# Pacing of the GpSimd indirect row gathers and scatters against expert-block progress in a two-group MoE, attention, MoE kernel

A Trainium2 kernel in raw Bass, reviewed for correctness before it was run.

## The reference

~~~python
import numpy as np
import jax
import jax.numpy as jnp
def _softmax(x, axis=-1):
    return jax.nn.softmax(x, axis=axis)
def _gelu(x):
    return jax.nn.gelu(x, approximate=True)
def _silu(x):
    return jax.nn.silu(x)
def _sigmoid(x):
    return jax.nn.sigmoid(x)
def _layernorm(x, axis=-1, eps=1e-05):
    m = jnp.mean(x, axis=axis, keepdims=True)
    v = jnp.var(x, axis=axis, keepdims=True)
    return (x - m) / jnp.sqrt(v + eps)
def _scatter_add(tgt, idx, src, axis=0):
    return tgt.at[idx].add(src)
def _segment_sum(src, seg, n):
    return jax.ops.segment_sum(src, seg, n)
kernel_name = 'mk_macaron_d1_jaxref_r8_60652c'
def setup_inputs(seed: int=0):
    np.random.seed(seed)
    _w = jnp.asarray
    def _L0_attn_setup():
        import jax, jax.numpy as jnp
        import numpy as np
        B, S, D = (4, 256, 128)
        key = jax.random.key(seed)
        k1, k2, k3, k4 = jax.random.split(key, 4)
        x = jax.random.normal(k1, (B, S, D), dtype=jnp.float32)
        Qw = jax.random.normal(k2, (D, D), dtype=jnp.float32) / 40
        Kw = jax.random.normal(k3, (D, D), dtype=jnp.float32) / 40
        Vw = jax.random.normal(k4, (D, D), dtype=jnp.float32) / 40
        return {'x': x, 'Qw': Qw, 'Kw': Kw, 'Vw': Vw}
    _L0_attn_in = _L0_attn_setup()
    def _L0_ffn_setup():
        import jax, jax.numpy as jnp
        import numpy as np
        B, S, D, H, E = (2, 256, 128, 512, 8)
        key = jax.random.key(seed)
        k0, k1, k2, k3 = jax.random.split(key, 4)
        x = jax.random.normal(k0, (B, S, D), dtype=jnp.float32)
        router_w = jax.random.normal(k1, (E, D), dtype=jnp.float32) * 0.02
        w1 = jax.random.normal(k2, (E, D, H), dtype=jnp.float32) * 0.02
        w2 = jax.random.normal(k3, (E, H, D), dtype=jnp.float32) * 0.02
        return {'x': x, 'router_w': router_w, 'w1': w1, 'w2': w2}
    _L0_ffn_in = _L0_ffn_setup()
    _d = {'L0_attn_x': _L0_attn_in['x'], 'L0_attn_Qw': _L0_attn_in['Qw'], 'L0_attn_Kw': _L0_attn_in['Kw'], 'L0_attn_Vw': _L0_attn_in['Vw'], 'L0_ffn_router_w': _L0_ffn_in['router_w'], 'L0_ffn_w1': _L0_ffn_in['w1'], 'L0_ffn_w2': _L0_ffn_in['w2']}
    _x0 = _d['L0_attn_x']
    _d['L0_attn_x'] = jax.random.normal(jax.random.fold_in(jax.random.key(seed), 1), (4, 512, 128), dtype=_x0.dtype)
    del _x0
    return _d
def reference(L0_attn_x, L0_attn_Qw, L0_attn_Kw, L0_attn_Vw, L0_ffn_router_w, L0_ffn_w1, L0_ffn_w2):
    def _L0_attn_ref(x, Qw, Kw, Vw):
        import jax, jax.numpy as jnp
        import numpy as np
        B, S, D = (4, 256, 128)
        Q = x @ Qw
        K = x @ Kw
        V = x @ Vw
        d = x.shape[-1]
        S_len = x.shape[-2]
        mask = jnp.where(jnp.tril(jnp.ones((S_len, S_len), dtype=x.dtype)) == 0, -jnp.inf, 0.0).astype(x.dtype)
        scores = jnp.einsum('bqd,bkd->bqk', Q, K) / jnp.sqrt(jnp.asarray(d, x.dtype))
        scores = scores + mask
        attn = jax.nn.softmax(scores, axis=-1)
        return jnp.einsum('bqk,bkd->bqd', attn, V)
    def _L0_ffn_ref(x, router_w, w1, w2):
        import jax, jax.numpy as jnp
        import numpy as np
        B, S, D, H, E = (2, 256, 128, 512, 8)
        b, s, d = x.shape
        e = router_w.shape[0]
        xf = x.reshape(-1, d)
        probs = jax.nn.softmax(xf @ router_w.T, axis=-1)
        topv, topi = jax.lax.top_k(probs, 2)
        topv = topv / (topv.sum(axis=-1, keepdims=True) + 1e-09)
        cw = (jax.nn.one_hot(topi, e, dtype=xf.dtype) * topv[..., None]).sum(axis=1)
        h = jax.nn.gelu(jnp.einsum('td,edh->teh', xf, w1), approximate=False)
        y = jnp.einsum('teh,ehd->ted', h, w2)
        out = jnp.einsum('te,ted->td', cw, y)
        return out.reshape(b, s, d)
    x = L0_attn_x
    x = x + 0.5 * _L0_ffn_ref(_layernorm(x, axis=-1), L0_ffn_router_w, L0_ffn_w1, L0_ffn_w2)
    x = x + _L0_attn_ref(_layernorm(x, axis=-1), L0_attn_Qw, L0_attn_Kw, L0_attn_Vw)
    x = x + 0.5 * _L0_ffn_ref(_layernorm(x, axis=-1), L0_ffn_router_w, L0_ffn_w1, L0_ffn_w2)
    return x
_drawn_inputs = setup_inputs
def setup_inputs(seed=0):
    import zlib
    import numpy as np
    out = dict(_drawn_inputs(seed))
    spreads = {}
    factors = {'L0_attn_Qw': 8.0, 'L0_attn_Kw': 8.0}
    for name, (base, spread) in spreads.items():
        noise = np.random.default_rng([zlib.crc32(name.encode()), seed]).standard_normal(out[name].shape)
        drawn = base * np.exp(spread * noise) if base else spread * noise
        out[name] = jnp.asarray(drawn.astype(out[name].dtype))
    for name, factor in factors.items():
        out[name] = (out[name] * factor).astype(out[name].dtype)
    return out
~~~

## The kernel before

This version passed the check below.

Parts that the change does not touch are left out, as marked.

~~~python
from contextlib import ExitStack
from itertools import chain
import concourse.bass as bass
from concourse import mybir
F32 = mybir.dt.float32
BF16 = mybir.dt.bfloat16
F16 = mybir.dt.float16
I32 = mybir.dt.int32
ALU = mybir.AluOpType
ACT = mybir.ActivationFunctionType
AX = mybir.AxisListType.X
P = 128
D = 128
H = 512
E = 8
TOP = 2
BATCH, SEQ = 4, 512
TILES = BATCH * SEQ // P
GROUPS = 2
GT = TILES // GROUPS
HALF = GT // 2
HC = H // P
MAX_BLOCKS = (GT * P * TOP + (P - 1) * E) // P
LAG = 4
UNROLL = 4
HEAD = LAG + UNROLL + (MAX_BLOCKS - LAG - UNROLL) % UNROLL
MIDDLE = LAG + (MAX_BLOCKS - LAG) % UNROLL
LONG_HEAD = HEAD + 2 * UNROLL
BLOCKS = GROUPS * MAX_BLOCKS
FILL_PARTS = 4
LN_EPS = 1e-5
TOPK_EPS = 1e-9
SCORE_SCALE = float(D) ** -0.5
MASKED = -3.0e38
RSQRT_MAGIC = float(0x5F3759DF)
NEWTON_STEPS = 3
def macaron(nc, x, q_w, k_w, v_w, router_w, w1, w2, out):
    with ExitStack() as ctx:
        def sb(name, shape, dt=F32):
            return ctx.enter_context(nc.sbuf_tensor(name, shape, dt))
        def sem(name):
            return ctx.enter_context(nc.semaphore(name))
        slots_in = nc.dram_tensor("slots_in", (MAX_BLOCKS * P, D), F32).ap()
        xn_rows = [nc.dram_tensor(f"xn_rows{g}", (GT * P, D), F32).ap() for g in range(GROUPS)]
        slots_out = [nc.dram_tensor(f"slots_out{g}", (MAX_BLOCKS * P, D), F32).ap() for g in range(GROUPS)]
        ROWS = TOP * GT * P
        final_rows = nc.dram_tensor("final_rows", (ROWS + MAX_BLOCKS * P, D), F32).ap()
        numbered_slots = nc.dram_tensor("numbered_slots", (MAX_BLOCKS * P, D + 1), F32).ap()
# ... lines 49 to 58 left out
        block_no = sb("block_no", [1, MAX_BLOCKS, E - 1])
        col_no, any_block_no = sb("col_no", [P, P]), sb("any_block_no", [P, MAX_BLOCKS])
        token_row = sb("token_row", [P, TOP, GT])
        numbered = sb("numbered", [P, MAX_BLOCKS, D + 1])
        xs = sb("xs", [P, TILES, D])
        xn_numbered = [sb(f"xn_numbered{k}", [P, GT, D + 1]) for k in range(TOP)]
        xn = [sb("xn0", [P, GT, D]), xn_numbered[0][:, :, 0:D]]
        stats = [sb(f"stats{g}", [P, GT, 6]) for g in range(GROUPS)]
        moments = sb("moments", [P, TILES, 2])
        var_eps, rstd, newton = sb("var_eps", [P, TILES]), sb("rstd", [P, TILES]), sb("newton", [P, TILES])
        half_bits = sb("half_bits", [P, TILES], I32)
        neg_mean = sb("neg_mean", [P, TILES])
        centred = [sb(f"centred{h}", [P, HALF, D]) for h in range(2)]
        xa = [sb(f"xa{g}", [P, GT, D]) for g in range(GROUPS)]
        nT = [sb(f"nT{g}", [P, 2, HALF * P]) for g in range(GROUPS)]
        logit, shifted, expd = sb("logit", [P, GT, E]), sb("shifted", [P, GT, E]), sb("expd", [P, GT, E])
        key, logit2, work = sb("key", [P, GT, E]), sb("logit2", [P, GT, E]), sb("work", [P, GT, E])
        pick1, pick2 = sb("pick1", [P, GT, E]), sb("pick2", [P, GT, E])
        picked16 = sb("picked16", [P, GT, E], BF16)
        top, best = sb("top", [P, GT]), sb("best", [P, GT])
        prob1, prob2, den = sb("prob1", [P, GT]), sb("prob2", [P, GT]), sb("den", [P, GT])
        gate = [sb(f"gate{g}", [P, TOP, GT]) for g in range(GROUPS)]
        over = sb("over", [P, E, GT])
        n_blocks, last_block, first_block = sb("n_blocks", [P, E]), sb("last_block", [P, E]), sb("first_block", [P, E])
        slot = sb("slot", [P, GT, E])
        slot_f = sb("slot_f", [P, TOP, GT])
        slot_of = [sb(f"slot_of{g}", [P, TOP, GT], I32) for g in range(GROUPS)]
        slot_row, slot_block = sb("slot_row", [P, TOP, GT], I32), sb("slot_block", [P, TOP, GT], I32)
        in_block = sb("in_block", [P, TOP * GT, MAX_BLOCKS])
        block_rows16 = sb("block_rows16", [P, TOP * GT, MAX_BLOCKS], F16)
        at_row16 = sb("at_row16", [P, TOP * GT, P], F16)
        row_in = [sb(f"row_in{g}", [P, MAX_BLOCKS], I32) for g in range(GROUPS)]
        past = sb("past", [1, MAX_BLOCKS, E - 1])
        expert_f = sb("expert_f", [1, MAX_BLOCKS])
        expert_at = sb("expert_at", [1, BLOCKS], I32)
        xb_numbered = [sb(f"xb_numbered{k}", [P, D + 1]) for k in range(UNROLL)]
        xb = [a[:, 0:D] for a in xb_numbered]
        xb_first = sb("xb_first", [P, MAX_BLOCKS, D])
        row_of = sb("row_of", [P, MAX_BLOCKS], I32)
        xT = [sb(f"xT{k}", [P, P]) for k in range(UNROLL)]
        w1_block = [sb(f"w1_block{k}", [P, H]) for k in range(UNROLL)]
        act = [sb(f"act{k}", [P, H]) for k in range(UNROLL)]
        yb = [sb(f"yb{k}", [P, D]) for k in range(UNROLL)]
        y_rows = [sb(f"y_rows{g}", [P, GT, TOP, D]) for g in range(GROUPS)]
        QT = [sb(f"QT{h}", [P, SEQ]) for h in range(2)]
        V = [sb(f"V{h}", [P, HALF, D]) for h in range(2)]
        probs = [[sb(f"probs{h}{k}", [P, SEQ]) for k in range(2)] for h in range(2)]
        probs_T = [sb(f"probs_T{h}", [P, SEQ]) for h in range(2)]
        neg_max = sb("neg_max", [P, TILES])
        row_sum, row_inv = sb("row_sum", [P, TILES]), sb("row_inv", [P, TILES])
        bank = [ctx.enter_context(nc.psum_tensor(f"bank{k}", [P, 512], F32)) for k in range(8)]
        xT_ps, h_ps, y_ps = bank[0:2], bank[2:4], bank[4:6]
        router_ps, route_ps = bank[6], bank[7]
        logit_ps, rank_ps = route_ps[:, 0:GT * E], route_ps[:, GT * E:2 * GT * E]
        count_ps = route_ps[:, 2 * GT * E:2 * GT * E + E]
        row_ps = route_ps[:, 2 * GT * E + 2 * E:2 * GT * E + 2 * E + MAX_BLOCKS]
        q_ps, v_ps = bank[4:6], bank[2:4]
        UNIT_BANKS = 6
        qw_kw_T_ps, qk_w_ps = bank[6][:, 0:2 * D], bank[6][:, 2 * D:3 * D]
        x_in = [[sem(f"x_in{g}{h}") for h in range(2)] for g in range(GROUPS)]
        router_in, attn_w_in, w1_in, w2_in = sem("router_in"), sem("attn_w_in"), sem("w1_in"), sem("w2_in")
        ident_set, consts = sem("ident_set"), sem("consts")
        slots_filled = sem("slots_filled")
        neg_mean_ready, centred_ready, rstd_ready = sem("neg_mean_ready"), sem("centred_ready"), sem("rstd_ready")
        xn_ready = sem("xn_ready")
        xn_stored = [sem(f"xn_stored{g}") for g in range(GROUPS)]
        one_hots, rows_written, rows_known = sem("one_hots"), sem("rows_written"), sem("rows_known")
        router_T_ps, router_T_sb = sem("router_T_ps"), sem("router_T_sb")
        dve_step = sem("dve_step")
        normed, nT_written, nT_copied = sem("normed"), sem("nT_written"), sem("nT_copied")
        logits_ready = sem("logits_ready")
        shifted_ready, expd_ready = sem("shifted_ready"), sem("expd_ready")
        picked_ready, ranked = sem("picked_ready"), sem("ranked")
        slotted, routed = sem("slotted"), sem("routed")
        numbered_set, slots_numbered = sem("numbered_set"), sem("slots_numbered")
        second_copied, row_known = sem("second_copied"), sem("row_known")
        final_stored = [sem(f"final_stored{k}") for k in range(UNROLL)]
        final_loaded = [sem(f"final_loaded{q}") for q in range(GT // 2)]
        scattered = [sem(f"scattered{g}") for g in range(GROUPS)]
        gathered = [[sem(f"gathered{g}_{t}") for t in range(GT)] for g in range(GROUPS)]
        x_fetched = [sem(f"x_fetched{k}") for k in range(UNROLL)]
        x_loaded = [sem(f"x_loaded{k}") for k in range(UNROLL)]
        y_stored = [sem(f"y_stored{k}") for k in range(UNROLL)]
        xT_ready, xT_copied = sem("xT_ready"), sem("xT_copied")
        w1_copied = sem("w1_copied")
        h_ready, act_ready = sem("h_ready"), sem("act_ready")
        y_ready, y_copied = sem("y_ready"), sem("y_copied")
        def pair(name):
            return [sem(f"{name}{h}") for h in range(2)]
        w_turned, w_T_copied, qk_w_written, qk_w_copied = (
            sem("w_turned"), sem("w_T_copied"), sem("qk_w_written"), sem("qk_w_copied"))
        q_written, v_written = pair("q_written"), pair("v_written")
        q_copied, v_copied = pair("q_copied"), pair("v_copied")
        scored, bias_ready, exped = pair("scored"), pair("bias_ready"), pair("exped")
        pT_written, pT_copied = pair("pT_written"), pair("pT_copied")
        o_written, attended = pair("o_written"), pair("attended")
        counted = sem("counted")
        combined, out_stored = sem("combined"), sem("out_stored")
        block = ctx.enter_context(nc.Block())
        NORM_OF_ROUTE = [0, 1, 3, 5]
        NORM_OF_ATTEND = [2, 4]
        CENTRED = [NORM_OF_ROUTE[0], NORM_OF_ROUTE[2]]
        NORMS_IN_ORDER = [NORM_OF_ROUTE[1], NORM_OF_ATTEND[0], NORM_OF_ATTEND[1], NORM_OF_ROUTE[3]]
        NT_BANKS = {NORM_OF_ROUTE[0]: (0, 1), NORM_OF_ROUTE[1]: (6, 6), NORM_OF_ROUTE[2]: (6, 2),
                    NORM_OF_ROUTE[3]: (6, 6), NORM_OF_ATTEND[0]: (6, 3), NORM_OF_ATTEND[1]: (6, 3)}
        def nT_ps(n, h):
            return bank[NT_BANKS[n][h]]
        def unit_ps(i, h):
            return bank[(2 * i + h) % UNIT_BANKS]
        def group_of_norm(n):
            return NORM_OF_ROUTE.index(n) % GROUPS if n in NORM_OF_ROUTE else NORM_OF_ATTEND.index(n)
        TRANSPOSES_BESIDE = 1
        LOGITS_BESIDE = 4
        RANKS_BESIDE = 7
        FIRST_TRANSPOSES_BESIDE = 0, 2
        COPIES_BESIDE = 1, 3
        FIRST_LOGITS_BESIDE = 4
        FIRST_RANKS_BESIDE = 9
        FIRST_ROWS_BESIDE = 15
        FIRST_FILL = 20
        TURN_W_BESIDE, QK_W_BESIDE = 17, 19
        FIRST_PIECES = (0, 1, 5, 6, 7, 10, 11, 12, 13, 14, 15, 16)
        FIRST_COMBINES = (36, 39, 42, 44)
        FIRST_NORM = 45
        RSTD_OF_ROWS = {0: 1, 2: 4}
        FINAL_PACE = 5
        LAST_GROUP = 2 * BLOCKS - MAX_BLOCKS
        ALONE = 0
        def nth(c, i):
            return c + UNROLL * i
        def uses(c, i):
            return c // UNROLL + 1 + i
        def run_steps(eng, m, step, table=None, head=HEAD, middle=MIDDLE, beside=None, at_switch=None):
            base = m * BLOCKS
            def steps(first, n, i):
                more = []
                if table:
                    regs, lag = table
                    b0, b1 = max(first - lag, 0), min(first + n - lag, BLOCKS)
                    offsets = regs[:max(b1 - b0, 0)]
                    if offsets:
                        eng.load(offsets, expert_at[0:1, bass.ds(b0 + UNROLL * i, b1 - b0)])
                    more = [{b: eng.snap(reg, min_val=0, max_val=(E - 1) * H)
                             for b, reg in zip(range(b0, b1), offsets)}]
                for s in range(first, first + n):
                    last = s - BLOCKS if first >= BLOCKS else -1
                    step([L for L in range(LAG + 1) if last < L <= s], base + s, s, i, *more)
                    if beside and i is ALONE:
                        beside(s)
            def alone(first, end):
                for s in range(first, end, UNROLL):
                    steps(s, min(UNROLL, end - s), ALONE)
            def loop(first, end):
                if first < end:
                    with eng.Fori(0, (end - first) // UNROLL) as i:
                        steps(first, UNROLL, i)
            alone(0, head)
            loop(head, MAX_BLOCKS)
            if at_switch:
                at_switch()
            alone(MAX_BLOCKS, MAX_BLOCKS + middle)
            loop(MAX_BLOCKS + middle, BLOCKS)
            alone(BLOCKS, BLOCKS + LAG)
        @block.sync
        def _(sp):
            x_tiles = x.rearrange("b (t p) d -> p (b t) d", p=P)
            for g in range(GROUPS):
                for h in range(2):
                    t0 = g * GT + h * HALF
                    sp.dma_start(xs[:, t0:t0 + HALF, :], x_tiles[:, t0:t0 + HALF, :]).then_inc(x_in[g][h], 16)
                if g == 0:
                    sp.dma_start(router_rows[:], router_w).then_inc(router_in, 16)
            for e in range(0, E, 2):
                sp.dma_start(w1_sb[:, e * H:(e + 2) * H].rearrange("d (e h) -> d e h", h=H),
                             w1[e:e + 2].rearrange("e d h -> d e h")).then_inc(w1_in, 16)
            for e in range(0, E, 2):
                sp.dma_start(w2_sb[:, e * H:(e + 2) * H].rearrange("p (e c d) -> p e c d", c=HC, d=D),
                             w2[e:e + 2].rearrange("e (c p) d -> p e c d", p=P)).then_inc(w2_in, 16)
            for dst, src in ((qw, q_w), (kw, k_w), (vw, v_w)):
                sp.dma_start(dst[:], src).then_inc(attn_w_in, 16)
            sp.wait_ge(normed, GT)
            sp.dma_start(xn_rows[1].rearrange("(p t) d -> p t d", p=P), xn[1]).then_inc(xn_stored[1], 16)
            def load(g, b, c, i):
                k = c % UNROLL
                last = c >= LAST_GROUP
                if c >= LAST_GROUP + UNROLL:
                    sp.wait_ge(row_known, c - LAST_GROUP + UNROLL * i - UNROLL + 1)
                elif c >= UNROLL:
                    sp.wait_ge(xT_ready, nth(c, i) - UNROLL + 1)
                here, source = (xb_numbered[k], numbered_slots) if last else (xb[k], slots_in)
                sp.dma_start(here[:], source[bass.ds(b * P, P), :]).then_inc(x_loaded[k], 16)
            def store(g, b, c, i):
                k = c % UNROLL
                sp.wait_ge(y_copied, nth(c, i) + 1)
                sp.dma_start(slots_out[g][bass.ds(b * P, P), :], yb[k][:]).then_inc(y_stored[k], 16)
            def fill_part(n):
                q = n % FILL_PARTS
                if n < FILL_PARTS:
                    flat = slots_in.rearrange("(p n) d -> p (n d)", p=P)
                    part = slice(q * MAX_BLOCKS * D // FILL_PARTS, (q + 1) * MAX_BLOCKS * D // FILL_PARTS)
                    if n == 0:
                        sp.wait_ge(w1_in, 16 * E // 2)
                    sp.dma_start(flat[:, part], w1_sb[:, part]).then_inc(slots_filled, 16)
                else:
                    if q == 0:
                        sp.wait_ge(numbered_set, TOP + 2)
                    first, end = q * MAX_BLOCKS // FILL_PARTS, (q + 1) * MAX_BLOCKS // FILL_PARTS
                    table = numbered_slots.rearrange("(p n) d -> p n d", p=P)
                    sp.dma_start(table[:, first:end, :], numbered[:, first:end, :]).then_inc(slots_numbered, 16)
            def first_expert_phase():
                for s in range(BLOCKS + LAG):
                    b = s - LAG
                    if b >= 0:
                        store(b // MAX_BLOCKS, b % MAX_BLOCKS, b, ALONE)
                    if s >= FIRST_FILL and s - FIRST_FILL < 2 * FILL_PARTS:
                        fill_part(s - FIRST_FILL)
            def last_expert_phase():
                base = BLOCKS
                def step(s, i):
                    for b, move in ((s + UNROLL, load), (s - LAG, store)):
                        if move is store and b >= MAX_BLOCKS:
                            continue
                        if 0 <= b < BLOCKS:
                            g = b // MAX_BLOCKS
                            move(g, b - g * MAX_BLOCKS + UNROLL * i, base + b, i)
                def steps(first, end):
                    for s in range(first, end):
                        step(s, ALONE)
                def loop(first, end):
                    with sp.Fori(0, (end - first) // UNROLL) as i:
                        for j in range(UNROLL):
                            step(first + j, i)
                sp.wait_ge(scattered[0], 16 * TOP * GT)
                for b in range(UNROLL):
                    load(0, b, base + b, ALONE)
                steps(0, HEAD)
                loop(HEAD, MAX_BLOCKS - UNROLL)
                sp.wait_ge(scattered[1], 16 * TOP * GT)
                steps(MAX_BLOCKS - UNROLL, MAX_BLOCKS + MIDDLE)
                loop(MAX_BLOCKS + MIDDLE, BLOCKS - UNROLL)
                steps(BLOCKS - UNROLL, BLOCKS + LAG)
            first_expert_phase()
            last_expert_phase()
            o_tiles = out.rearrange("b (t p) d -> p (b t) d", p=P)
            def store_out(t):
                sp.wait_ge(combined, TILES + t + 2)
                sp.dma_start(o_tiles[:, t:t + 2, :], xs[:, t:t + 2, :]).then_inc(out_stored, 16)
            for t in range(0, GT, 2):
                store_out(t)
            for k in range(UNROLL):
                stored = len([b for b in range(MAX_BLOCKS) if b % UNROLL == k])
                sp.wait_ge(final_stored[k], 16 * stored)
            final_tiles = final_rows[0:ROWS, :].rearrange("(p n) d -> p (n d)", p=P)
            for q in range(GT // 2):
                t = slice(2 * q, 2 * q + 2)
                part = slice(2 * q * TOP * D, 2 * (q + 1) * TOP * D)
                sp.dma_start(y_rows[1][:, t].rearrange("p t k d -> p (t k d)"),
                             final_tiles[:, part]).then_inc(final_loaded[q], 16)
            for t in range(GT, TILES, 2):
                store_out(t)
            sp.wait_ge(out_stored, 16 * TILES // 2)
        @block.gpsimd
        def _(pool):
            pool.memset(ident[:], 0.0).then_inc(ident_set, 1)
            pool.memset(ident16[:], 0.0).then_inc(consts, 1)
            pool.memset(before16[:], 1.0).then_inc(consts, 1)
            pool.memset(ones16[:], 1.0).then_inc(consts, 1)
            pool.memset(causal16[:], 0.0).then_inc(consts, 1)
            pool.wait_ge(ident_set, 1)
            pool.affine_select(out=ident[:], in_=ident[:], compare_op=ALU.not_equal, fill=1.0, base=0,
                               pattern=[[-1, P]], channel_multiplier=1).then_inc(ident_set, 1)
            pool.wait_ge(consts, 4)
            pool.affine_select(out=ident16[:], in_=ident16[:], compare_op=ALU.not_equal, fill=1.0, base=0,
                               pattern=[[-1, P]], channel_multiplier=1).then_inc(consts, 1)
            pool.affine_select(out=before16[:], in_=before16[:], compare_op=ALU.is_gt, fill=0.0, base=0,
                               pattern=[[1, P]], channel_multiplier=-1).then_inc(consts, 1)
            pool.affine_select(out=causal16[:], in_=causal16[:], compare_op=ALU.is_ge, fill=MASKED, base=0,
                               pattern=[[-1, P]], channel_multiplier=1).then_inc(consts, 1)
            pool.iota(rev_e[:], [[-1, E]], base=E, channel_multiplier=0,
                      allow_small_or_imprecise_dtypes=True).then_inc(consts, 1)
            pool.iota(block_floor[:], [[0, E], [P, GT]], base=0, channel_multiplier=0,
                      allow_small_or_imprecise_dtypes=True).then_inc(consts, 1)
            pool.iota(any_block_no[:], [[1, MAX_BLOCKS]], base=0, channel_multiplier=0,
                      allow_small_or_imprecise_dtypes=True).then_inc(consts, 1)
            pool.iota(col_no[:], [[1, P]], base=0, channel_multiplier=0,
                      allow_small_or_imprecise_dtypes=True).then_inc(consts, 1)
            pool.iota(token_row[:], [[0, TOP], [1, GT]], base=0, channel_multiplier=GT,
                      allow_small_or_imprecise_dtypes=True).then_inc(consts, 1)
            pool.iota(block_no[:], [[1, MAX_BLOCKS], [0, E - 1]], base=0, channel_multiplier=0,
                      allow_small_or_imprecise_dtypes=True).then_inc(consts, 1)
            for k in range(TOP):
                pool.iota(xn_numbered[k][:, :, D], [[TOP, GT]], base=k, channel_multiplier=TOP * GT,
                          allow_small_or_imprecise_dtypes=True).then_inc(numbered_set, 1)
            pool.iota(numbered[:, :, D], [[1, MAX_BLOCKS]], base=ROWS, channel_multiplier=MAX_BLOCKS,
                      allow_small_or_imprecise_dtypes=True).then_inc(numbered_set, 1)
            def normalise_rows(r):
                g = r % GROUPS
                if r == 2:
                    pool.wait_ge(xn_stored[0], 16)
                pool.wait_ge(rstd_ready, RSTD_OF_ROWS[r])
                for t in range(GT):
                    n = g * GT + t
                    pool.tensor_scalar(xn[g][:, t, :], xs[:, n, :], moments[:, n, 0:1], rstd[:, n:n + 1],
                                       ALU.subtract, ALU.mult).then_inc(xn_ready, 1)
            def gather_in(g):
                pool.wait_ge(xn_stored[g], 16)
                pool.wait_ge(rows_known, g + 1)
                for b in range(MAX_BLOCKS):
                    c = g * MAX_BLOCKS + b
                    if c >= UNROLL:
                        pool.wait_ge(x_fetched[c % UNROLL], 16 * (c // UNROLL))
                    if g:
                        pool.wait_ge(xT_ready, b + 1)
                    pool.indirect_dma_start(
                        xb_first[:, b, :], None, xn_rows[g],
                        bass.IndirectOffsetOnAxis(ap=row_in[g][:, b:b + 1], axis=0)).then_inc(x_fetched[c % UNROLL], 16)
            def scatter(r):
                g = r % GROUPS
                pool.wait_ge(slotted, r + 1)
                for t in range(GT):
                    for k in range(TOP):
                        here, rows = slots_in, xn[g][:, t, :]
                        if r == 3:
                            here, rows = numbered_slots, xn_numbered[k][:, t, :]
                        pool.indirect_dma_start(
                            here, bass.IndirectOffsetOnAxis(ap=slot_of[g][:, k, t:t + 1], axis=0),
                            rows, None).then_inc(scattered[g], 16)
            def gather(p):
                g = p % GROUPS
                for k in range(UNROLL):
                    done = len([G for G in range((p + 1) * MAX_BLOCKS) if G % UNROLL == k])
                    pool.wait_ge(y_stored[k], 16 * done)
                for t in range(GT):
                    for k in range(TOP):
                        pool.indirect_dma_start(
                            y_rows[g][:, t, k, :], None, slots_out[g],
                            bass.IndirectOffsetOnAxis(ap=slot_of[g][:, k, t:t + 1], axis=0)
                        ).then_inc(gathered[g][t], 16)
                        yield
            def store_final(b):
                G = BLOCKS + MAX_BLOCKS + b
                pool.wait_ge(row_known, b + 1)
                pool.wait_ge(y_copied, G + 1)
                pool.indirect_dma_start(
                    final_rows, bass.IndirectOffsetOnAxis(ap=row_of[:, b:b + 1], axis=0),
                    yb[G % UNROLL][:], None).then_inc(final_stored[b % UNROLL], 16)
            normalise_rows(0)
            gather_in(0)
            gather_in(1)
            for p in range(GROUPS):
                for _ in gather(p):
                    pass
            normalise_rows(2)
            pool.wait_ge(xn_ready, 2 * GT)
            pool.wait_ge(slots_filled, 16 * FILL_PARTS)
            scatter(2)
            pool.wait_ge(slots_numbered, 16 * FILL_PARTS)
            pool.wait_ge(second_copied, GT // 2)
            scatter(3)
            returning = gather(2)
            assert len([b for b in range(MAX_BLOCKS) if b % FINAL_PACE]) >= TOP * GT
            for b in range(MAX_BLOCKS):
                store_final(b)
                if b % FINAL_PACE:
                    next(returning, None)
        @block.scalar
        def _(sc):
            def copy_nT(n, h):
                g, idx = group_of_norm(n), 2 * n + h
                sc.wait_ge(nT_written, idx + 1)
                nc.scalar.copy(nT[g][:, h, :], nT_ps(n, h)[:]).then_inc(nT_copied, 1)
            def centre(r, h):
                sc.wait_ge(neg_mean_ready, r + h + 1)
                if r:
                    sc.wait_ge(nT_written, h + 1)
                for t in range(HALF):
                    n = (r % GROUPS) * GT + h * HALF + t
                    nc.scalar.activation(centred[h][:, t, :], xs[:, n, :], ACT.Identity,
                                         bias=neg_mean[:, n:n + 1]).then_inc(centred_ready, 1)
            def exp_logits(r):
                sc.wait_ge(shifted_ready, r + 1)
                nc.scalar.activation(expd[:], shifted[:], ACT.Exp).then_inc(expd_ready, 1)
            offset_regs = [sc.alloc_register(f"offset_act{n}") for n in range(UNROLL)]
            def expert_step(stages, c, s, i, offset):
                if 1 in stages:
                    G, k = nth(c - 1, i), (c - 1) % UNROLL
                    if c - 1 >= UNROLL:
                        sc.wait_ge(h_ready, G - UNROLL + 1)
                    nc.scalar.copy(w1_block[k][:], w1_sb[:, bass.ds(offset[s - 1], H)]).then_inc(w1_copied, 1)
                if 2 in stages:
                    G, k = nth(c - 2, i), (c - 2) % UNROLL
                    sc.wait_ge(h_ready, G + 1)
                    if c - 2 >= UNROLL:
                        sc.wait_ge(y_ready, G - UNROLL + 1)
                    nc.scalar.activation(act[k][:], h_ps[(c - 2) % 2][:], ACT.Gelu).then_inc(act_ready, 1)
            def expert_phase(m, **beside):
                sc.wait_ge(routed, GROUPS * m + 1)
                run_steps(sc, m, expert_step, table=(offset_regs, 1),
                          at_switch=lambda: sc.wait_ge(routed, GROUPS * (m + 1)), **beside)
            def project(a):
                for h in range(2):
                    sc.wait_ge(q_written[h], a + 1)
                    nc.scalar.copy(QT[h][:], q_ps[h][:]).then_inc(q_copied[h], 1)
            def attend(a):
                def soften(i, h):
                    n, t, w = HALF * a + i, GT * a + HALF * h + i, (i + 1) * P
                    sc.wait_ge(bias_ready[h], n + 1)
                    if n >= 2:
                        sc.wait_ge(pT_written[h], n - 1)
                    nc.scalar.activation(probs[h][n % 2][:, 0:w], unit_ps(i, h)[:, 0:w], ACT.Exp,
                                         bias=neg_max[:, t:t + 1],
                                         accum_out=row_sum[:, t:t + 1]).then_inc(exped[h], 1)
                def copy_pT(i, h):
                    n, w = HALF * a + i, (i + 1) * P
                    sc.wait_ge(pT_written[h], n + 1)
                    if n:
                        sc.wait_ge(o_written[h], n)
                    nc.scalar.copy(probs_T[h][:, 0:w], unit_ps(i, h)[:, 0:w]).then_inc(pT_copied[h], 1)
                units = [(i, h) for i in range(HALF) for h in range(2)]
                soften(*units[0])
                soften(*units[1])
                for u in range(GT):
                    if u + 2 < GT:
                        soften(*units[u + 2])
                    copy_pT(*units[u])
            def copy_both(n):
                copy_nT(n, 0)
                copy_nT(n, 1)
            sc.wait_ge(router_T_ps, 1)
            nc.scalar.copy(router_T[:], router_ps[:, 0:E]).then_inc(router_T_sb, 1)
            for h in range(2):
                centre(0, h)
                copy_nT(NORM_OF_ROUTE[0], h)
            sc.wait_ge(xn_ready, GT)
            sc.dma_start(xn_rows[0].rearrange("(p t) d -> p t d", p=P), xn[0][:]).then_inc(xn_stored[0], 16)
            exp_logits(0)
            sc.wait_ge(w1_in, 16 * E // 2)
            nc.scalar.copy(numbered[:, :, 0:D], w1_sb[:, 0:MAX_BLOCKS * D].rearrange("p (n d) -> p n d", d=D)
                           ).then_inc(numbered_set, 1)
            def copy_beside(s):
                if s in COPIES_BESIDE:
# ... lines 500 to 525 left out
        def _(dve):
# ... lines 527 to 676 left out
            def expert_step(stages, c, s, i):
                m = (c - s) // BLOCKS
                if 0 in stages:
                    G, k = nth(c, i), c % UNROLL
                    dve.wait_ge(xT_ready, G + 1)
                    if c >= UNROLL:
                        dve.wait_ge(h_ready, G - UNROLL + 1)
                    v.tensor_copy(xT[k][:], xT_ps[c % 2][:, 0:P]).then_inc(xT_copied, 1)
                    b = s - MAX_BLOCKS
                    if m == 1 and b >= 0:
                        v.tensor_copy(row_of[:, b:b + 1], xb_numbered[k][:, D:D + 1]).then_inc(row_known, 1)
                if LAG in stages:
# ... lines 689 to 691 left out
                    b = s - LAG - MAX_BLOCKS
                    if m == 1 and b >= UNROLL:
                        dve.wait_ge(final_stored[b % UNROLL], 16 * (b // UNROLL + i))
                    elif c3 >= UNROLL:
# ... lines 696 to 801 left out
            def beside_last(s):
                q, r = divmod(s - (MAX_BLOCKS + LAG - 2) - 2 * FINAL_PACE, FINAL_PACE)
                if s < MAX_BLOCKS:
                    next(pieces, None)
                elif 0 <= q < GT // 2 and r == 0:
                    combine(2, pair_of(q))
                    combined_pairs.append(q)
# ... lines 809 to 815 left out
        def _(pe):
            offset_regs = [pe.alloc_register(f"offset_pe{n}") for n in range(UNROLL)]
            def transpose_normed(n, h):
                g, idx = group_of_norm(n), 2 * n + h
                if idx >= 2:
                    pe.wait_ge(nT_copied, idx - 1)
                if h and NT_BANKS[n][0] == NT_BANKS[n][1]:
                    pe.wait_ge(nT_copied, idx)
                if n == NORM_OF_ATTEND[1] and not h:
                    pe.wait_ge(nT_copied, idx - 1)
                for t in range(HALF):
# ... lines 827 to 865 left out
            def expert_phase(m, **beside):
                def step(stages, c, s, i, offset):
                    if 0 in stages:
                        G, k = nth(c, i), c % 2
                        tokens = xb[c % UNROLL][:] if m else xb_first[:, s % MAX_BLOCKS, :]
                        if m:
                            pe.wait_ge(x_loaded[c % UNROLL], 16 * uses(c - BLOCKS, i))
                        else:
                            pe.wait_ge(x_fetched[c % UNROLL], 16 * uses(c, i))
                        if c >= 2:
                            pe.wait_ge(xT_copied, G - 1)
                        nc.tensor.transpose(xT_ps[k][:, 0:P], tokens, ident[:]).then_inc(xT_ready, 1)
                    if 2 in stages:
                        c2 = c - 2
# ... lines 880 to 982 left out
            expert_phase(0, head=MAX_BLOCKS, middle=MAX_BLOCKS, beside=route_second)
            pe.wait_ge(y_copied, BLOCKS)
            pe.wait_ge(qk_w_copied, 1)
            transpose_both(NORM_OF_ATTEND[0])
# ... lines 987 to 1008 left out
_INS = ['L0_attn_x', 'L0_attn_Qw', 'L0_attn_Kw', 'L0_attn_Vw', 'L0_ffn_router_w', 'L0_ffn_w1', 'L0_ffn_w2']
def kernel(**inputs):
# ... lines 1011 to 1016 left out
    for name in _INS:
        a = _np.ascontiguousarray(inputs[name])
        arrays[f"in_{name}"] = a
        args.append(nc.dram_tensor(f"in_{name}", a.shape, _mybir.dt.from_np(a.dtype), kind="ExternalInput").ap())
    out = nc.dram_tensor("out", inputs['L0_attn_x'].shape, _mybir.dt.float32, kind="ExternalOutput").ap()
# ... lines 1022 to 1025 left out
~~~

## The change

The change issues the Pool engine's indirect DMAs in bursts instead of as early as the buffers allow. In `gather_in`, each fifth block's row fetch waits until the tensor engine's transposes are within a few blocks of it. In `scatter(3)`, the rows of later token tiles are held until the last expert phase has reached set blocks. Data, addresses and all existing waits stay as they were; the aim is to spread descriptor generation and DMA traffic over the expert phases.

~~~diff
--- before.py
+++ after.py
@@ -175,13 +175,15 @@
         FIRST_LOGITS_BESIDE = 4
         FIRST_RANKS_BESIDE = 9
         FIRST_ROWS_BESIDE = 15
         FIRST_FILL = 20
+        BURST, BURST_LEAD = 5, 3
         TURN_W_BESIDE, QK_W_BESIDE = 17, 19
         FIRST_PIECES = (0, 1, 5, 6, 7, 10, 11, 12, 13, 14, 15, 16)
         FIRST_COMBINES = (36, 39, 42, 44)
         FIRST_NORM = 45
         RSTD_OF_ROWS = {0: 1, 2: 4}
+        LAST_BURSTS = {2: 12, 4: 15, 6: 18}
         FINAL_PACE = 5
         LAST_GROUP = 2 * BLOCKS - MAX_BLOCKS
         ALONE = 0
         def nth(c, i):
@@ -366,8 +368,10 @@
                 for b in range(MAX_BLOCKS):
                     c = g * MAX_BLOCKS + b
                     if c >= UNROLL:
                         pool.wait_ge(x_fetched[c % UNROLL], 16 * (c // UNROLL))
+                    if b % BURST == 0 and c >= BURST:
+                        pool.wait_ge(xT_ready, c - BURST_LEAD)
                     if g:
                         pool.wait_ge(xT_ready, b + 1)
                     pool.indirect_dma_start(
                         xb_first[:, b, :], None, xn_rows[g],
@@ -375,8 +379,10 @@
             def scatter(r):
                 g = r % GROUPS
                 pool.wait_ge(slotted, r + 1)
                 for t in range(GT):
+                    if r == 3 and t in LAST_BURSTS:
+                        pool.wait_ge(xT_ready, BLOCKS + LAST_BURSTS[t])
                     for k in range(TOP):
                         here, rows = slots_in, xn[g][:, t, :]
                         if r == 3:
                             here, rows = numbered_slots, xn_numbered[k][:, t, :]
~~~

## The check

The check is the build for the chip, then a run in the instruction-level simulator with its race detector on. The run must end, and the outputs must be finite and agree with the reference within bounds. The ways it can end:

A. it passes
B. a data race: two accesses to the same memory (SBUF, PSUM or DRAM) that nothing orders, a PSUM bank conflict among them
C. a semaphore race: a wait that different increments can meet, or an increment or clear that is not ordered with a wait and can change what the wait sees
D. deadlock or hang: instructions wait on each other for ever, whether the build finds the cycle, the simulator stops, or the run times out
E. NaN or inf turns up in an output or on the way
F. wrong values: finite, but they differ from the reference by more than the check allows
G. a read of memory that was never written or still holds another tile's data, or an access out of bounds
H. the build refuses the kernel: no space, an operand or instruction that the hardware rules do not allow, or a check of the builder such as low-precision accumulation
I. the chip stops the program with an error

## The review, before the run

Sizes: GT = 8, MAX_BLOCKS = 23, BLOCKS = 46, LAG = UNROLL = 4, HEAD = 11, MIDDLE = 7.

**What the diff can break.** It only adds `wait_ge` calls on Pool. No address, shape, dtype or increment changes, so numerics, layout and bounds stay as in the passing version. Extra waits cannot unorder accesses that were ordered. `xT_ready` is raised only by PE's block transposes in the code shown, one at a time and in order, so a larger threshold adds no semaphore ambiguity. What remains is whether each threshold can be reached while Pool is stopped at it.

**`gather_in(0)`.** Waits fall at c = 5, 10, 15, 20 for `xT_ready` ≥ 2, 7, 12, 17. Five or more blocks are already issued each time, and PE needs only blocks 0..16 for the last. The routing of group 1 beside these steps uses DVE, ACT, PE and the SP store of `xn[1]`, none of it behind Pool's gathers. Safe.

**`gather_in(1)`, early bursts.** c = 23, 28, 33, 38 wait for 20, 25, 30, 35. `rows_known` ≥ 2 comes from the pieces up to step 16. The existing `pool.wait_ge(xT_ready, b + 1)` still protects the reuse of `xb_first`. Safe.

**`gather_in(1)`, last burst.** At b = 20, c = 43, Pool waits for `xT_ready` ≥ 40, meaning blocks 0..39 are transposed. Before the change, the largest `xT_ready` wait in this function was 23.

Pool's program order is `gather_in(0)`, `gather_in(1)`, then `gather(p)` for p = 0 and 1. So `gather(0)`, the only producer of `gathered[0][t]` at this stage, now sits behind `xT_ready` ≥ 40.

The consumer is DVE. `FIRST_COMBINES = (36, 39, 42, 44)` gives four steps for the four tile pairs of group 0, ahead of `FIRST_NORM = 45`. The body is left out, but the combine must read `y_rows[0]` and so must wait on `gathered[0]`. The visible analogue is `combine(2, pair_of(q))` in `beside_last`.

`run_steps` calls `beside(s)` after `step(...)`. When DVE stops in the combine beside step 36, it has copied blocks 0..36, so `xT_copied` = 37.

PE waits `pe.wait_ge(xT_copied, G - 1)` before each transpose:
- Block 38 needs 37 and can pass, which makes `xT_ready` at most 39.
- Block 39 needs 38, which is DVE's step 37.

The cycle is:
- Pool at c = 43 waits for `xT_ready` 40.
- PE at block 39 waits for `xT_copied` 38.
- DVE beside step 36 waits for `gathered[0][0]`.
- That gather is queued on Pool behind c = 43.

It misses by one count. Each engine is an in-order stream joined to the others only by semaphores (the Trainium skill, "Trainium Architecture — The Big Picture"), so nothing can step around it. `x_fetched` and the stores do not help, since blocks up to 42 are already in SBUF.

**`scatter(3)`.** t = 2, 4, 6 wait for 58, 61, 64. The value 64 means blocks b = 0..17 of the last phase's first group, which depend on `scattered[0]` only.
- SP's `sp.wait_ge(scattered[1], ...)` comes after its steps up to 18, so loads up to block 22 and stores up to block 14 are already issued.
- `yb` reuse first needs the store of block 15 at DVE step 23, after PE's step 17.

These waits are reachable.

**Least trust:** `pool.wait_ge(xT_ready, c - BURST_LEAD)` at c = 43, against the combine at step 36. The remaining doubt is that the first-phase combine body is not shown.

Chances: A 15%, B 1%, C 2%, D 79%, E 0.5%, F 1%, G 0.5%, H 0.5%, I 0.5%.

Forecast: D

## The result

The version deadlocked.

~~~text
DeadlockException: Deadlock detected!
simulate(): machine quiescent with 14 timeline(s) still parked — deadlock:
  core 0 I-147: parked on SemWait { wait: SyncWait { sync_type: semaphore, id: 181, ant_name: Some("y_copied"), wait_mode: sem_ge_imm, wait_value: Some(34), wait_reg: None }, receive_overhead_ns: 0 }
  core 0 I-1543: parked on SemWait { wait: SyncWait { sync_type: semaphore, id: 178, ant_name: Some("h_ready"), wait_mode: sem_ge_imm, wait_value: Some(38), wait_reg: None }, receive_overhead_ns: 4 }
  core 0 I-2658: parked on SemWait { wait: SyncWait { sync_type: semaphore, id: 147, ant_name: Some("gathered0_0"), wait_mode: sem_ge_imm, wait_value: Some(32), wait_reg: None }, receive_overhead_ns: 7 }
  core 0 I-2660: parked on DeviceAcquire { device: Engine { engine: DVE, component: WAIT_STAGE }, role: OTHER, parts: DeviceParts { mask: 65535, mode: 0 } }
  core 0 I-2662: parked on DeviceAcquire { device: Engine { engine: DVE, component: WAIT_STAGE }, role: OTHER, parts: DeviceParts { mask: 65535, mode: 0 } }
  core 0 I-2664: parked on DeviceAcquire { device: Engine { engine: DVE, component: WAIT_STAGE }, role: OTHER, parts: DeviceParts { mask: 65535, mode: 0 } }
  core 0 I-2666: parked on DeviceAcquire { device: Engine { engine: DVE, component: WAIT_STAGE }, role: OTHER, parts: DeviceParts { mask: 65535, mode: 0 } }
  core 0 I-2668: parked on DeviceAcquire { device: Engine { engine: DVE, component: WAIT_STAGE }, role: OTHER, parts: DeviceParts { mask: 65535, mode: 0 } }
  core 0 I-2670: parked on DeviceAcquire { device: Engine { engine: DVE, component: WAIT_STAGE }, role: OTHER, parts: DeviceParts { mask: 65535, mode: 0 } }
  core 0 I-2672: parked on DeviceAcquire { device: Engine { engine: DVE, component: WAIT_STAGE }, role: OTHER, parts: DeviceParts { mask: 65535, mode: 0 } }
  core 0 I-5256: parked on DeviceAcquire { device: Engine { engine: PE, component: WAIT_STAGE }, role: OTHER, parts: DeviceParts { mask: 65535, mode: 0 } }
  core 0 I-5256: parked on SemWait { wait: SyncWait { sync_type: semaphore, id: 176, ant_name: Some("xT_copied"), wait_mode: sem_ge_imm, wait_value: Some(38), wait_reg: None }, receive_overhead_ns: 29 }
  core 0 I-5259: parked on DeviceAcquire { device: Engine { engine: PE, component: WAIT_STAGE }, role: OTHER, parts: DeviceParts { mask: 65535, mode: 0 } }
  core 0 I-680: parked on SemWait { wait: SyncWait { sync_type: semaphore, id: 175, ant_name: Some("xT_ready"), wait_mode: sem_ge_imm, wait_value: Some(40), wait_reg: None }, receive_overhead_ns: 8 }
  Core 0: PE waits for DVE, DVE waits for PL, PL waits for PE.
[cut]
~~~

## The repair

A later version passed the same check. Against the failing version:

~~~diff
--- before.py
+++ after.py
@@ -171,24 +171,25 @@
         LOGITS_BESIDE = 4
         RANKS_BESIDE = 7
         FIRST_TRANSPOSES_BESIDE = 0, 2
         COPIES_BESIDE = 1, 3
         FIRST_LOGITS_BESIDE = 4
         FIRST_RANKS_BESIDE = 9
         FIRST_ROWS_BESIDE = 15
         FIRST_FILL = 20
         BURST, BURST_LEAD = 5, 3
+        FIRST_RETURN_WAITS = {2: 33, 4: 36, 6: 39}
+        LAST_SCATTER_WAITS = {3: 12, 6: 15}
         TURN_W_BESIDE, QK_W_BESIDE = 17, 19
         FIRST_PIECES = (0, 1, 5, 6, 7, 10, 11, 12, 13, 14, 15, 16)
         FIRST_COMBINES = (36, 39, 42, 44)
         FIRST_NORM = 45
         RSTD_OF_ROWS = {0: 1, 2: 4}
-        LAST_BURSTS = {2: 12, 4: 15, 6: 18}
         FINAL_PACE = 5
         LAST_GROUP = 2 * BLOCKS - MAX_BLOCKS
         ALONE = 0
         def nth(c, i):
             return c + UNROLL * i
         def uses(c, i):
             return c // UNROLL + 1 + i
         def run_steps(eng, m, step, table=None, head=HEAD, middle=MIDDLE, beside=None, at_switch=None):
             base = m * BLOCKS
@@ -363,44 +364,46 @@
                     pool.tensor_scalar(xn[g][:, t, :], xs[:, n, :], moments[:, n, 0:1], rstd[:, n:n + 1],
                                        ALU.subtract, ALU.mult).then_inc(xn_ready, 1)
             def gather_in(g):
                 pool.wait_ge(xn_stored[g], 16)
                 pool.wait_ge(rows_known, g + 1)
                 for b in range(MAX_BLOCKS):
                     c = g * MAX_BLOCKS + b
                     if c >= UNROLL:
                         pool.wait_ge(x_fetched[c % UNROLL], 16 * (c // UNROLL))
-                    if b % BURST == 0 and c >= BURST:
-                        pool.wait_ge(xT_ready, c - BURST_LEAD)
                     if g:
                         pool.wait_ge(xT_ready, b + 1)
+                    elif b and b % BURST == 0:
+                        pool.wait_ge(xT_ready, b - BURST_LEAD)
                     pool.indirect_dma_start(
                         xb_first[:, b, :], None, xn_rows[g],
                         bass.IndirectOffsetOnAxis(ap=row_in[g][:, b:b + 1], axis=0)).then_inc(x_fetched[c % UNROLL], 16)
             def scatter(r):
                 g = r % GROUPS
                 pool.wait_ge(slotted, r + 1)
                 for t in range(GT):
-                    if r == 3 and t in LAST_BURSTS:
-                        pool.wait_ge(xT_ready, BLOCKS + LAST_BURSTS[t])
+                    if r == 3 and t in LAST_SCATTER_WAITS:
+                        pool.wait_ge(xT_ready, BLOCKS + LAST_SCATTER_WAITS[t])
                     for k in range(TOP):
                         here, rows = slots_in, xn[g][:, t, :]
                         if r == 3:
                             here, rows = numbered_slots, xn_numbered[k][:, t, :]
                         pool.indirect_dma_start(
                             here, bass.IndirectOffsetOnAxis(ap=slot_of[g][:, k, t:t + 1], axis=0),
                             rows, None).then_inc(scattered[g], 16)
             def gather(p):
                 g = p % GROUPS
                 for k in range(UNROLL):
                     done = len([G for G in range((p + 1) * MAX_BLOCKS) if G % UNROLL == k])
                     pool.wait_ge(y_stored[k], 16 * done)
                 for t in range(GT):
+                    if p == 0 and t in FIRST_RETURN_WAITS:
+                        pool.wait_ge(xT_ready, FIRST_RETURN_WAITS[t])
                     for k in range(TOP):
                         pool.indirect_dma_start(
                             y_rows[g][:, t, k, :], None, slots_out[g],
                             bass.IndirectOffsetOnAxis(ap=slot_of[g][:, k, t:t + 1], axis=0)
                         ).then_inc(gathered[g][t], 16)
                         yield
             def store_final(b):
                 G = BLOCKS + MAX_BLOCKS + b
                 pool.wait_ge(row_known, b + 1)
~~~

## Which parts matter

Each of these was run through the same check:

- only the part of the repair at lines 180 to 180 (from `TURN_W_BESIDE, QK_W_BESIDE = 17, 19`) of the failing version: deadlocked, as before
- only the part of the repair at lines 372 to 376 (from `if b % BURST == 0 and c >= BURST:`) of the failing version: passed the check

## Why

The fault is one pair of added lines in `gather_in`:

`if b % BURST == 0 and c >= BURST:`
`pool.wait_ge(xT_ready, c - BURST_LEAD)`

With `MAX_BLOCKS` = 23, group 1 meets this test at b = 0, 5, 10, 15 and 20, so c = 23, 28, 33, 38 and 43. The thresholds are 20, 25, 30, 35 and 40. The last is the `xT_ready` wait for 40 in the tool's list. The older wait there, `pool.wait_ge(xT_ready, b + 1)`, asks for only 21 at that trip and never for more than 23.

Code order on each engine:

- **Pool:** `gather_in(0)`, `gather_in(1)`, then `gather(0)`. The gathers that raise `gathered[0][0]` come after the stop at c = 43. They wait only for the stored rows of blocks 0 to 22, which are long done.
- **DVE:** within step 36 it copies block 36's transpose, then block 32's expert output, and then runs `beside(36)`. The first entry of `FIRST_COMBINES` is 36. DVE is parked on `gathered0_0` ≥ 32, which is two gathers of 16. The copy for block 37, in step 37, comes after that wait.
- **PE:** it runs `pe.wait_ge(xT_copied, G - 1)` before each block's transpose from the third on. The parked value 38 means G = 39. Block 38 needed 37 and went through, so `xT_ready` can reach 39 and no more.

Pool therefore waits for PE's block 39. PE waits for DVE's copy of block 37, and DVE waits for a gather that follows Pool's stop. The tool says the same: "PE waits for DVE, DVE waits for PL, PL waits for PE."

The other parked engines are consequences:

- SP's `y_copied` 34 is the store of block 33, which DVE would copy in step 37.
- The `h_ready` 38 wait matches ACT's Gelu for block 37 in step 39, which PE's stopped step 39 would feed.

In the repair, the run of lines 372 to 376 alone passed, so that part decides. It makes the burst wait an `elif b and b % BURST == 0` under `if g:`. Group 0 keeps its thresholds 2, 7, 12 and 17. Group 1 falls back to `b + 1`, at most 23, which PE passes long before DVE reaches step 36.

This is a cure and not a silencing. An unreachable wait is gone, and the wait that protects the reuse of `xb_first` remains.

The constants alone deadlocked as before, since they change nothing in that wait. The smaller set of `scatter(3)` waits is not needed: the passing part still had `LAST_BURSTS` with thresholds 58, 61 and 64. `FIRST_RETURN_WAITS` in `gather(0)` is a new form of pacing and removes no fault.

No run removed the five group 1 waits one at a time. The tool and the counts point at c = 43 alone: Pool was parked on 40, so it had already passed 20, 25, 30 and 35, and 35 at c = 38 lies below 39. By the same count a lead of 4 would ask for 39, which PE can reach; that was not run. The body of `combine` is left out above, so its wait is known from the tool's `gathered0_0` line.

## On a chip

The chip would hang too: the cycle is made of semaphore waits in in-order instruction streams, and no checker rule is involved. This rests on the Trainium skill, "Debugging Trainium Hangs", which gives an unsatisfiable set of semaphore waits as a cause of kernel hangs and describes the execution timeout that follows; no chip run is shown.

## The review in hindsight

The review was right about the letter, the place and the numbers. The deciding step was to read Pool's stream past the changed function: "`gather(0)`, the only producer of `gathered[0][t]` at this stage, now sits behind `xT_ready` ≥ 40." A check of `gather_in` alone would have found every buffer and count in order.

The second step was to count both sides at the stop. DVE beside step 36 leaves `xT_copied` at 37, and "Block 39 needs 38". That fixed `xT_ready` at 39 against a threshold of 40, and the tool printed 38 and 40.

Its main inference was that a combine beside step 36 waits on `gathered[0]`. It drew this from `FIRST_COMBINES`, the need to read `y_rows[0]` and the visible `combine` call in `beside_last`, and marked the missing body as a doubt; the tool's `gathered0_0` line confirms it.

Its finding that the `scatter(3)` waits are reachable is supported by the passing part, which kept `LAST_BURSTS` unchanged.

## What to carry to other kernels

When a pacing wait is added to an engine's stream, list what that engine does after it, and ask whether the awaited progress needs any of that later work. Then count the highest value the semaphore can reach while the engine stands there, through every other engine's own waits. Here 39 was reachable and 40 was asked. Work the last trip of the loop separately: the same formula was harmless for the first group, and by the counts it failed only at the second group's last burst.
